# A change to a kernel

A Trainium2 kernel in raw Bass. Each change is traced through the code before it is run; then its result is given, and at the end why.

## The inputs

From the reference program:

~~~python
kernel_name = 'mk_decoder_postln_d1_seqx_r8_88cdb5'
~~~

The reference program's inputs, by name, type and shape:

~~~text
x: float32 [8, 256, 128]
ctx_1024: float32 [8, 512, 128]
L0_attn_ln_gamma: float32 [128]
L0_attn_ln_beta: float32 [128]
L0_attn_w_qkv: float32 [128, 3072]
L0_attn_w_out: float32 [1024, 128]
L0_attn_log_temp: float32 [1]
L0_xattn_Wq: float32 [128, 128]
L0_xattn_bq: float32 [128]
L0_xattn_Wk: float32 [128, 128]
L0_xattn_bk: float32 [128]
L0_xattn_Wv: float32 [128, 128]
L0_xattn_bv: float32 [128]
L0_xattn_ln_gamma: float32 [128]
L0_xattn_ln_beta: float32 [128]
L0_ffn_W1: float32 [512, 128]
L0_ffn_b1: float32 [512]
L0_ffn_W2: float32 [128, 512]
L0_ffn_b2: float32 [128]
~~~

## The kernel

This version passes the check below. Parts that the changes do not touch are left out, as marked.

~~~python
from contextlib import ExitStack
import numpy as np
import concourse.bass as bass
from concourse import mybir
F32, BF16 = mybir.dt.float32, mybir.dt.bfloat16
I16, U16, I32 = mybir.dt.int16, mybir.dt.uint16, mybir.dt.int32
ALU = mybir.AluOpType
ACT = mybir.ActivationFunctionType
AX = mybir.AxisListType
P = 128
B, N, D = 8, 256, 128
S = 512
HEADS, DH = 16, 64
INNER = HEADS * DH
TOK = B * N
TILES = TOK // P
OFFSET = 129.0
GROUPS = HEADS // 4
UNIT = 1024
BANK = 512
HID = 512
HC = HID // P
XHEADS = 16
XDH = D // XHEADS
EPS = 1e-5
TINY = 1e-8
STAGES = 4
KB = 512
FLOOR = -0.5 + 2.0 ** -16
GROW = float(np.nextafter(np.float32(127.25 / 127), np.float32(0)))
HALF_RANGE = float(np.float32(2 / 127.25))
FINE = 2.0 ** 14
WHOLE = 1.5 * 2.0 ** 23
def head_of(g, pos):
    return 4 * g + 2 * (pos % 2) + pos // 2
def decoder_layer(nc, x, ctx_in, at_g, at_b, w_qkv, w_out, log_temp, x_wq, x_bq, x_wk, x_bk, x_wv,
                  x_bv, x_g, x_b, w1, b1, w2, b2, out, m_dram, bv_dram, debug=None):
    ctx = ExitStack()
    sems = {}
    with ctx:
        ctx.enter_context(nc.allow_non_contiguous_dma(reason="small vectors"))
        mem = ctx.enter_context(nc.sbuf_tensor("mem", [P, 200 * KB], BF16))
        def at(kb, shape, dt):
            n = int(np.prod(shape)) * (2 if dt in (F32, I32) else 1)
            start = int(kb * KB)
            v = mem[:, start:start + n]
            if dt != BF16:
                v = v.bitcast(dt)
            if len(shape) > 1:
                names = "abcd"[:len(shape)]
                v = v.rearrange(f"p ({' '.join(names)}) -> p {' '.join(names)}",
                                **{c: s for c, s in zip(names[1:], shape[1:])})
            return v
        def sb(name, shape, dt=F32):
            return ctx.enter_context(nc.sbuf_tensor(name, shape, dt))
        ps = ctx.enter_context(nc.psum_tensor("ps", [P, 8, BANK], F32))
        def sem(name):
            if name not in sems:
                sems[name] = ctx.enter_context(nc.semaphore(name))
            return sems[name]
        x_in = at(0, [TILES, D], F32)
        xn = at(8, [TILES, D], F32)
# ... lines 63 to 85 left out
        FINE_RING = 3
# ... lines 87 to 105 left out
        def o_pair(bb, u):
            return o_fv[:, bb, u // 2, (u % 2) * UNIT:(u % 2 + 1) * UNIT]
        x_again = at(128, [TILES, D], F32)
        xm_again = at(136, [B, D], F32)
# ... lines 110 to 138 left out
        diag = fold1[:].bitcast(F32).rearrange("p (k x) n -> p k (x n)", x=2)
        shift = diag[:, 2:4].rearrange("p k n -> p (k n)")
        ident_g = diag[:, 1]
        run_o = sb("run_o", [P, 1, UNIT], BF16)
# ... lines 143 to 161 left out
        SUM_BANK = 6
        stats = at(199, [TILES, 6], F32)
        mv = at(199.5, [TILES, 2], F32)
        sd = sb("sd", [P, TILES])
        rsd = sb("rsd", [P, TILES])
        newton = at(199.75, [TILES], F32)
        var_eps = at(199.875, [TILES], F32)
        nmr = at(199.875, [TILES], F32)
        nmr0 = sb("nmr0", [P, TILES])
        d_max = sb("d_max", [P, 24])
# ... lines 172 to 191 left out
        def col(name):
            names.setdefault(name, len(names))
            assert len(names) <= 64
            return c[:, names[name]:names[name] + 1]
        block = ctx.enter_context(nc.Block())
        QKV_UNITS = 12
        QKV_MAX_DVE = (3, 7, 11)
        CODE_UNITS = GROUPS * QKV_UNITS
        QKV_CODE_DVE = (4, 9, 13, 19, 23, 26, 30, 34, 38, 41, 45)
        DOT_UNITS = 8
        DOT_MAX_DVE = (3, 7)
        HID_UNITS = [(2 * k + j, h) for k in range(HC // 2) for h in range(2) for j in range(2)]
        QKV_MAX_RING = 3
        QKV_RING = 3
        O_RING = 3
        DOT_RING = 4
        CODE_RING = 3
        LN_TURN = {"ln1": 0, "ln2": 1, "ln4": 2, "ln3": 0}
        def ln_sem(name, what):
            return sem(("ln3_" if name == "ln3" else "ln_") + what)
        def ln_count(name, q):
            return 4 * LN_TURN[name] + q + 1
        def rank(u, mine):
            return sum(1 for k in range(u + 1) if k in mine)
        def split(n, dve):
            return [u for u in range(n) if u not in dve], list(dve)
        @block.sync
        def _(sp):
            x_pairs = x.rearrange("b (p c) d -> p b (c d)", c=2)
            x_in_pairs = x_in.rearrange("p (b c) d -> p b (c d)", c=2)
            for q in range(4):
                batches = slice(2 * q, 2 * q + 2)
                sp.dma_start(x_in_pairs[:, batches], x_pairs[:, batches]).then_inc(sem(f"x_part{q}"), 16)
            sp.dma_start(w_qkv_f, w_qkv).then_inc(sem("w_loaded"), 16)
# ... lines 226 to 228 left out
            def stage_group(phase, grp, slot):
                sp.wait_ge(sem(f"dots_{phase}_unit"), 2 * grp + 2)
                sp.dma_start(stage[:, slot], qk_g[:, grp]).then_inc(sem(f"staged_{phase}{slot}"), 16)
# ... lines 232 to 239 left out
            def transpose_group(grp):
                slot = grp % FINE_RING
                sp.wait_ge(sem("fine"), 2 * grp + 6)
                sp.dma_start_transpose(
                    t_g[:, grp], fine_ring[slot].rearrange("p c n -> p (c n)").bitcast(BF16),
                ).then_inc(sem(f"transposed{slot}"), 16)
# ... lines 246 to 273 left out
            for q in range(4):
                sp.wait_ge(sem("y_ready"), q + 1)
                sp.wait_ge(sem("y_ready_act"), q + 1)
                sp.dma_start(out_v[:, 2 * q:2 * q + 2], y_pairs[:, 2 * q:2 * q + 2]).then_inc(sem("stored"), 16)
            sp.wait_ge(sem("stored"), 64)
        @block.gpsimd
        def _(pool):
            pl = nc.gpsimd
            count = [0]
            def link(ins):
                ins.then_inc(sem("pool_chain"), 1)
                count[0] += 1
                pool.wait_ge(sem("pool_chain"), count[0])
            pl.memset(ones[:], 1.0)
            pl.memset(ones_b[:], 1.0)
            pl.memset(ones_bf[:], 1.0)
            pl.memset(ident[:], 0.0)
            link(pl.memset(mask[:], float(1.0 / np.sqrt(XDH))))
            link(pl.affine_select(out=ident[:], in_=ident[:], compare_op=ALU.not_equal, fill=1.0,
                                  base=0, pattern=[[-1, P]], channel_multiplier=1))
            m3 = mask[:].rearrange("p (h e) -> p h e", h=XHEADS)
            link(pl.affine_select(out=m3, in_=m3, compare_op=ALU.is_ge, fill=0.0, base=0,
                                  pattern=[[-XDH, XHEADS], [0, XDH]], channel_multiplier=1))
            link(pl.affine_select(out=m3, in_=m3, compare_op=ALU.is_ge, fill=0.0, base=XDH - 1,
                                  pattern=[[XDH, XHEADS], [0, XDH]], channel_multiplier=-1))
            pl.memset(col("eps"), EPS)
            pl.memset(col("floor"), FLOOR)
            pl.memset(fine_c[:], FINE)
            pl.memset(s512[:], float(S))
            pl.tensor_scalar(ident_b[:], ident[:], 1.0, 0.0, ALU.mult, ALU.add).then_inc(sem("consts"), 1)
            pl.memset(ctx_sb[:, :, D:D + 1], 1.0).then_inc(sem("ctx_ones"), 1)
            pool.wait_ge(sem("lt_loaded"), 16)
            link(pl.tensor_scalar(col("lt"), lt[:], 88.0, -80.0, ALU.min, ALU.max))
            link(pl.tensor_scalar(k_i[:], col("lt"), float(np.log2(np.e)), 0.0, ALU.mult, ALU.add))
            link(pl.tensor_scalar(col("k"), k_i[:], 1.0, 0.0, ALU.mult, ALU.add))
            hi = 0.693359375
            lo = float(np.log(2.0) - hi)
            link(pl.tensor_scalar(col("khi"), col("k"), -hi, 0.0, ALU.mult, ALU.add))
            link(pl.tensor_tensor(col("r0"), col("lt"), col("khi"), ALU.add))
            link(pl.tensor_scalar(col("klo"), col("k"), -lo, 0.0, ALU.mult, ALU.add))
            link(pl.tensor_tensor(col("r"), col("r0"), col("klo"), ALU.add))
            link(pl.tensor_scalar(col("p"), col("r"), 1.0 / 40320, 1.0 / 5040, ALU.mult, ALU.add))
            for f in (720.0, 120.0, 24.0, 6.0, 2.0, 1.0, 1.0):
                link(pl.tensor_tensor(col("p"), col("p"), col("r"), ALU.mult))
                link(pl.tensor_scalar(col("p"), col("p"), 1.0, 1.0 / f, ALU.mult, ALU.add))
            link(pl.tensor_scalar(k_i[:], col("k"), 128.0, 127.0 * 128, ALU.mult, ALU.add))
            link(pl.tensor_scalar(col("2k"), k_i[:].bitcast(BF16), 1.0, 0.0, ALU.mult, ALU.add))
            pl.tensor_tensor(col("temp_raw"), col("p"), col("2k"), ALU.mult).then_inc(sem("temp_raw"), 1)
            link(pl.memset(pick[:], 0.0))
            pl.memset(pick[:, 15:16], 1.0)
            pl.memset(pick[:, 47:48], 1.0)
            link(pl.memset(minus[:], 0.0))
            link(pl.affine_select(out=minus[:], in_=minus[:], compare_op=ALU.not_equal, fill=-OFFSET,
                                  base=0, pattern=[[-1, 2 * B]], channel_multiplier=1))
            pl.affine_select(out=minus[:], in_=minus[:], compare_op=ALU.not_equal, fill=-OFFSET,
                             base=-32, pattern=[[-1, 2 * B]], channel_multiplier=1).then_inc(sem("ctx_ones"), 1)
            pool.wait_ge(sem("xbv_ready"), 1)
            rest = xbv_col
            for k in range(3):
                link(pl.tensor_scalar(xbv_bf[:, k], rest[:], 1.0, 0.0, ALU.mult, ALU.add))
                ins = pl.tensor_scalar(xbv_parts[:, k], xbv_bf[:, k], 1.0, 0.0, ALU.mult, ALU.add)
                if k < 2:
                    link(ins)
                    link(pl.tensor_tensor(xbv_rest[:], rest[:], xbv_parts[:, k], ALU.subtract))
                    rest = xbv_rest
            ins.then_inc(sem("xbv_parts"), 1)
            pool.sem_inc(sem("fine"), 4)
            def fine_unit(unit):
                grp, u = unit // 2, unit % 2
                slot = grp % FINE_RING
                if u == 0 and grp >= FINE_RING:
                    pool.wait_ge(sem(f"transposed{slot}"), 16 * (grp // FINE_RING))
                pool.wait_ge(sem("row_scale"), unit + 1)
                for pos in range(4):
                    ins = pl.tensor_scalar(fine_ring[slot][:, u, pos * N:(pos + 1) * N],
                                           e_ring[:, unit % 4, pos], r_now[:, unit % 4, pos:pos + 1], FLOOR,
                                           ALU.mult, ALU.add)
                ins.then_inc(sem("fine"), 1)
            for unit in range(B * DOT_UNITS):
                fine_unit(unit)
            def x1_beta(q):
                pool.wait_ge(sem("x1_part"), 4)
                pool.wait_ge(sem("x1_part_act"), 4)
                pl.tensor_tensor(x1b[:, 4 * q:4 * q + 4], x1[:, 4 * q:4 * q + 4],
                                 gb_x[:, 1:2].to_broadcast((P, 4, D)), ALU.add).then_inc(sem("x1b_ready"), 1)
            def gamma_n2(q):
                pool.wait_ge(sem("n2_ready"), q + 1)
                pl.tensor_tensor(t1[:, 4 * q:4 * q + 4], t2[:, 4 * q:4 * q + 4],
                                 gb_x[:, 0:1].to_broadcast((P, 4, D)), ALU.mult).then_inc(sem("n2_scaled"), 1)
            def x2_b2(q):
                pool.wait_ge(sem("x2_ready"), q + 1)
                pool.wait_ge(sem("x2_ready_act"), q + 1)
                pl.tensor_tensor(x2b[:, 4 * q:4 * q + 4], x2[:, 4 * q:4 * q + 4],
                                 b2_b.to_broadcast((P, 4, D)), ALU.add).then_inc(sem("x2b_ready"), 1)
            pool.wait_ge(sem("rows_again"), 48)
            for step, q in (
                    (x1_beta, 0), (x1_beta, 1), (x1_beta, 2), (gamma_n2, 0), (x1_beta, 3), (gamma_n2, 1),
                    (gamma_n2, 2), (x2_b2, 0), (x2_b2, 1), (gamma_n2, 3), (x2_b2, 2), (x2_b2, 3)):
                step(q)
            pool.wait_ge(sem("hid_inv"), 1)
            for h in range(2):
                cols = slice(h * UNIT, (h + 1) * UNIT)
                pl.tensor_scalar(hid_i[:, 2, cols], hid[:, 2, cols], col("inv"), 0.0, ALU.mult, ALU.add)\
                    .then_inc(sem("hid_i_pool"), 1)
        @block.tensor
        def _(pe):
            te = nc.tensor
            def mm(o_, l_, r_, start=True, stop=True):
                return te.matmul(o_, l_, r_, start=start, stop=stop)
            n_across = [0]
            def across_bf(bank):
                n_across[0] += 1
                pe.wait_ge(sem("diagonals"), n_across[0])
                mm(ps[:, bank, 0:P], ones_bf[:], diag_b[:, 0]).then_inc(sem("across"), 1)
            def across(bank, src, n):
                n_across[0] += 1
                pe.wait_ge(sem("diagonals"), n_across[0])
                for k in range(0, n, 4):
                    m = min(4, n - k)
                    last = mm(ps[:, bank + k // 4, 0:m * P],
                              ones[:], src[:, k:k + m].rearrange("p k n -> p (k n)"))
                last.then_inc(sem("across"), 1)
            def keep_clock(n, bank):
                for _ in range(2 * n):
                    mm(ps[:, bank, 0:P], ones_bf[:], ones_bf[:])
            pe.wait_ge(sem("consts"), 1)
            keep_clock(14, 6)
            across(7, diag6, 2)
            keep_clock(16, 6)
            for q in range(4):
                pe.wait_ge(sem("xn_ready"), q + 1)
                pe.wait_ge(sem("xn_act"), q + 1)
                for t in range(4 * q, 4 * q + 4):
                    last = te.transpose(ps[:, t // 4, (t % 4) * P:(t % 4 + 1) * P], xn[:, t], ident[:])
                if q % 2:
                    last.then_inc(sem("xnT_ps"), 1)
            pe.wait_ge(sem("xw_loaded"), 48)
            for k in range(2):
                last = te.transpose(ps[:, 7, (2 + k) * P:(3 + k) * P], xw_n[:, 1 + k], ident[:])
            last.then_inc(sem("xw_T_ps"), 1)
            keep_clock(36, 6)
            def gram_half(b, part):
                bank, pos = (6, 7, 6)[b // 3], b % 3
                for k in range(2 * part, 2 * part + 2):
                    last = mm(ps[:, bank, pos * (D + 1):(pos + 1) * (D + 1)], ctx_sb[:, 4 * b + k, 0:D],
                              ctx_sb[:, 4 * b + k], k == 0, k == 3)
                if part == 1 and b in (2, 5, 7):
                    last.then_inc(sem("gram_ps"), 1)
            pe.wait_ge(sem("xw_T"), 1)
            across(7, diag6[:, 2:4], 2)
            pe.wait_ge(sem("ctx_ones"), 1)
            pe.wait_ge(sem("ctx_loaded"), 16)
            for b in range(3):
                for part in range(2):
                    gram_half(b, part)
            GRAM_AT = (3, 5, 8, 10, 13, 15, 18, 20, 23, 25)
            def sums_of_ctx():
                te.transpose(ps[0:B, 7, 0:D], cs_col, ident[:])
                mm(ps[0:B, 7, D:2 * D], cs_col, xw_T[:, 1], True, False)
                mm(ps[0:B, 7, D:2 * D], s512[:], bkv[0:1, 1], False, True).then_inc(sem("sums_ps"), 1)
            def a1_main(half, b):
                mm(ps[:, 6 + half, b * P:(b + 1) * P], gram[:, 4 * half + b, 0:D], xw_T[:, 1], b == 0, False)
            def a1_bias(half):
                mm(ps[:, 6 + half, :], cs_T, bv_sel[:, 4 * half:4 * half + 4].rearrange("p b d -> p (b d)"),
                   False, True).then_inc(sem("a1_ps"), 1)
            def ctx_work(n):
                if n == GRAM_AT[0]:
                    pe.wait_ge(sem("wh_scale"), 1)
                if n == GRAM_AT[6]:
                    pe.wait_ge(sem("gram_ready"), 1)
                if n in GRAM_AT:
                    gram_half(3 + GRAM_AT.index(n) // 2, GRAM_AT.index(n) % 2)
                if n == 29:
                    pe.wait_ge(sem("gram_ready"), 3)
                    pe.wait_ge(sem("bias_rows"), 4)
                    sums_of_ctx()
                if n in (31, 32, 33, 34):
                    a1_main(0, n - 31)
# ... lines 452 to 461 left out
            def qkv_unit(gi, u, slot):
                for k in range(2):
                    if u < 8:
                        jj, kind, half = u // 4, (u // 2) % 2, u % 2
                        tok = half * UNIT + k * BANK
                        last = mm(ps[:, 2 * slot + k, :], w5[:, kind, gi, jj], hT_codes[:, tok:tok + BANK])
                    else:
                        last = mm(ps[:, 2 * slot + k, :], hT_t[:, gi, u - 8], w_v[:, k * BANK:(k + 1) * BANK])
                return last
            def free_slot(i, u, n, ring, dve, act_sem, dve_sem):
                acts, dves = split(n, dve)
                old = u - ring
                back = 1 if old < 0 else 0
                old %= n
                if old in dves:
                    pe.wait_ge(sem(dve_sem), (i + 1 - back) * len(dves) + rank(old, dves))
                else:
                    pe.wait_ge(sem(act_sem), (i + 1 - back) * len(acts) + rank(old, acts))
# ... lines 480 to 490 left out
            def kv_main(half):
                mm(ps[:, 6 + half, :], xw_T[:, 0], a1[:, 4 * half:4 * half + 4].rearrange("p b d -> p (b d)"),
                   True, False)
            def kv_bias(half):
                for b in range(4 * half, 4 * half + 4):
                    last = mm(ps[:, 6 + half, (b % 4) * P:(b % 4 + 1) * P], bk_sel[:, b], r2,
                              False, b % 4 == 3)
                last.then_inc(sem("kv_ps"), 1)
            def xm_half(half):
                mm(ps[:, 6 + half, :], xw_n[:, 0], kvm[:, 4 * half:4 * half + 4].rearrange("p b d -> p (b d)"),
                   True, False)
                mm(ps[:, 6 + half, :], ident[:], ident[:].rearrange("p (o d) -> p o d", o=1).to_broadcast((P, 4, D)),
                   False, True).then_inc(sem("xm_ps"), 1)
            def xbv_part(part):
                for b in range(4 * part, 4 * part + 4):
                    last = mm(ps[:, 6, b:b + 1], kvm[:, b], xbq_col[:])
                last.then_inc(sem("xbv_ps"), 1)
# ... lines 508 to 543 left out
            def dots_unit(u, slot):
                cq, st = u % 2, stage[:, u // 2]
                for pos in (0, 2, 1, 3):
                    part = slice(DH * (pos // 2), DH * (pos // 2) + DH)
                    last = mm(ps[:, 2 * slot + pos // 2, (pos % 2) * N:(pos % 2 + 1) * N],
                              st[part, pos % 2, cq * P:(cq + 1) * P], st[part, 2 + pos % 2, :])
                return last
            with pe.Fori(0, B) as b:
                for u in range(DOT_UNITS):
# ... lines 553 to 587 left out
            for grp in range(B * GROUPS):
# ... lines 589 to 595 left out
                for pj in range(2):
                    pair = 2 * g + pj
                    cols = slice(pj * N, (pj + 1) * N)
                    row = 2 * b + pair // 4
                    mm(ps[:, bank, cols], v_sums[:, (pair % 4) * P:(pair % 4 + 1) * P],
# ... lines 601 to 635 left out
            def transpose_x1(q):
                pe.wait_ge(sem("x1_part"), q + 1)
                pe.wait_ge(sem("x1_part_act"), q + 1)
                for t in range(4 * q, 4 * q + 4):
                    last = te.transpose(ps[:, 4 + t // 4, (t % 4) * P:(t % 4 + 1) * P], x1[:, t], ident[:])
                last.then_inc(sem("x1T_ps"), 1)
            def cross_attention(q):
                pe.wait_ge(sem("x1T_ready"), q + 1)
                rows = xbv_again[:, 2 * q:2 * q + 2].rearrange("k b (o d) -> k b o d", o=1)
                mm(ps[:, q].rearrange("p (b o d) -> p b o d", b=2, o=2), ones_b[:],
                   rows.to_broadcast((3, 2, 2, D)), True, False)
                for t in range(4 * q, 4 * q + 4):
                    last = mm(ps[:, t // 4, (t % 4) * P:(t % 4 + 1) * P], x1T[:, t * P:(t + 1) * P],
                              xm_again[:, t // 2], False, t % 4 == 3)
                last.then_inc(sem("att_ps"), 1)
# ... lines 651 to 688 left out
        def _(act):
# ... lines 690 to 699 left out
            def sqrt_of(name):
                act.wait_ge(sem(name + "_var"), 1)
                sc.activation(sd[:], mv[:, :, 1], ACT.Sqrt, bias=col("eps"), scale=1.0)\
                    .then_inc(sem(name + "_sd"), 1)
                act.wait_ge(sem("bkv_loaded"), 32)
            act.wait_ge(sem("consts"), 1)
            sc.activation(col("warm"), col("eps"), ACT.Sqrt)
            def bias_rows(first, end):
                for b in range(first, end):
                    sc.activation(bv_sel[:, b], bkv[:, 1], ACT.Copy, scale=ident[0:B, b:b + 1])
                    ins = sc.activation(bk_sel[:, b], bkv[:, 0], ACT.Copy, scale=ident[0:B, b:b + 1])
                ins.then_inc(sem("bias_rows"), 1)
# ... lines 712 to 714 left out
            for q in range(4):
                for t in range(4 * q + 2, 4 * q + 4):
                    ins = sc.activation(xn[:, t], x_in[:, t], ACT.Identity, scale=rsd[:, t:t + 1], bias=nmr0[:, t:t + 1])
                ins.then_inc(sem("xn_act"), 1)
            act.wait_ge(sem("gb_codes"), 1)
# ... lines 720 to 726 left out
            def gram_eviction(part):
                b0, nb = 3 * part, (3, 3, 2)[part]
                act.wait_ge(sem("gram_ps"), part + 1)
                sc.activation(gram[:, b0:b0 + nb].rearrange("p b d -> p (b d)"), ps[:, (6, 7, 6)[part], 0:nb * (D + 1)],
                              ACT.Copy).then_inc(sem("gram_ready"), 1)
# ... lines 732 to 770 left out
                def batch(i, first):
                    for k, u in enumerate(acts):
                        act.wait_ge(sem(f"{phase}_max_unit"), i * n + u + 1 + prime)
                        act.wait_ge(sem(f"{phase}_folded"), i * len(acts) + k + 1)
                        s = 2 * (u % ring)
                        sc.activation(run_max[:, k] if first and k < 2 else abs_t[:, k % 3],
                                      ps[:, s:s + 2].rearrange("p a n -> p (a n)"),
                                      ACT.Abs, scale=scale).then_inc(sem(f"{phase}_max_act"), 1)
# ... lines 779 to 828 left out
            def late_integers():
                act.wait_ge(sem("late_max"), 4)
                for last in range(B * GROUPS - FINE_RING, B * GROUPS):
                    act.wait_ge(sem(f"transposed{last % FINE_RING}"), 16 + 16 * (last // FINE_RING))
                sc.activation(w_out_i.rearrange("p j d -> p (j d)"), w_out_f.rearrange("p j d -> p (j d)"), ACT.Copy,
                              scale=i4[:, 3:4]).then_inc(sem("w_out_i"), 1)
                sc.activation(w1_i.rearrange("p j d -> p (j d)"), w1_f.rearrange("p j d -> p (j d)"), ACT.Copy,
                              scale=i2w[:, 0:1]).then_inc(sem("mlp_i"), 1)
                sc.activation(w2_i, w2_f, ACT.Copy, scale=i2w[:, 1:2]).then_inc(sem("mlp_i"), 1)
# ... lines 838 to 867 left out
            def sqrt_part(name, q):
                act.wait_ge(ln_sem(name, "var"), ln_count(name, q))
                sc.activation(sd[:, 4 * q:4 * q + 4], mv[:, 4 * q:4 * q + 4, 1], ACT.Sqrt, bias=col("eps"),
                              scale=1.0).then_inc(ln_sem(name, "sd"), 1)
            def x1T_part(q):
                act.wait_ge(sem("x1T_ps"), q + 1)
                sc.activation(x1T[:, q * BANK:(q + 1) * BANK], ps[:, 4 + q, :], ACT.Copy).then_inc(sem("x1T_ready"), 1)
            def norm2(q):
                act.wait_ge(ln_sem("ln2", "shift"), ln_count("ln2", q))
                for t in range(4 * q, 4 * q + 4):
                    ins = sc.activation(t2[:, t], ps[:, t // 4, (t % 4) * P:(t % 4 + 1) * P], ACT.Identity,
                                        scale=rsd[:, t:t + 1], bias=nmr[:, t:t + 1])
                ins.then_inc(sem("n2_ready"), 1)
            def norm_act(name, dst, src, q, done):
                act.wait_ge(ln_sem(name, "shift"), ln_count(name, q))
                for t in range(4 * q + 2, 4 * q + 4):
                    ins = sc.activation(dst[:, t], src[:, t], ACT.Identity, scale=rsd[:, t:t + 1], bias=nmr[:, t:t + 1])
                ins.then_inc(sem(done), 1)
            def norm1(q):
                norm_act("ln1", x1, xr, q, "x1_part_act")
            def norm3(q):
                norm_act("ln3", x2, t3, q, "x2_ready_act")
            def norm4(q):
                norm_act("ln4", y_out, xr, q, "y_ready_act")
            def sqrt1(q):
                sqrt_part("ln1", q)
            def sqrt2(q):
                sqrt_part("ln2", q)
            def sqrt3(q):
                sqrt_part("ln3", q)
            for step, q in (
                    (sqrt1, 0), (sqrt1, 1), (norm1, 0), (norm1, 1), (sqrt1, 2), (x1T_part, 0), (sqrt1, 3), (norm1, 2),
                    (x1T_part, 1), (norm1, 3), (x1T_part, 2), (sqrt2, 0), (norm2, 0), (sqrt2, 1), (norm2, 1),
                    (x1T_part, 3), (sqrt2, 2), (sqrt3, 0), (norm2, 2), (norm3, 0), (sqrt3, 1), (sqrt2, 3), (norm3, 1),
                    (norm2, 3), (sqrt3, 2), (norm3, 2), (sqrt3, 3), (norm3, 3)):
                step(q)
            sc.activation(col("warm"), col("eps"), ACT.Gelu)
# ... lines 905 to 916 left out
            for h in range(2):
                for hc in (1, 3):
                    cols = slice(h * UNIT, (h + 1) * UNIT)
                    sc.activation(hid_i[:, hc, cols], hid[:, hc, cols], ACT.Copy, scale=col("inv"))\
                        .then_inc(sem("hid_i_act"), 1)
            def sqrt4(q):
                sqrt_part("ln4", q)
# ... lines 924 to 926 left out
        def _(dve):
            ve = nc.vector
            count = [0]
            def link(ins):
                ins.then_inc(sem("dve_chain"), 1)
                count[0] += 1
                dve.wait_ge(sem("dve_chain"), count[0])
            def ts(o_, i_, s1, s2, op0, op1=None):
                if op1 is None:
                    return ve.tensor_scalar(o_, i_, s1, None, op0)
                return ve.tensor_scalar(o_, i_, s1, s2, op0, op1)
            def absmax(o_, i_):
                return ve.tensor_reduce(o_, i_, AX.X, ALU.max, apply_absolute_value=True)
            def across(vals, n, dg, bank, res, grown=0):
                across_send(vals, n, dg, grown)
                across_take(n, bank, res)
            n_taken = [0]
            def across_send(vals, n, dg, grown=0):
                for k in range(n):
                    ins = ts(dg[:, k], ident[:], vals[:, k:k + 1], GROW if k < grown else 1.0, ALU.mult, ALU.mult)
                ins.then_inc(sem("diagonals"), 1)
            def across_bf(bank, value, spread):
                ve.scalar_tensor_tensor(diag_b[:, 0], spread, value, diag_b[:, 0], ALU.mult, ALU.max)\
                    .then_inc(sem("diagonals"), 1)
                across_take(1, bank, col("x"))
            def across_take(n, bank, res):
                n_taken[0] += 1
                dve.wait_ge(sem("across"), n_taken[0])
                for k in range(0, n, 4):
                    m = min(4, n - k)
                    ins = ve.tensor_reduce(res[:, k:k + m],
                                           ps[:, bank + k // 4, 0:m * P].rearrange("p (k n) -> p k n", n=P),
                                           AX.X, ALU.max)
                link(ins)
            def scale_of(grown, n, s_out, inv_out, factor=HALF_RANGE, over=float(0x7F000000), done=None):
                bits = s_out.bitcast(I32)
                link(ts(s_out, grown, factor, TINY * GROW * HALF_RANGE, ALU.mult, ALU.max))
                link(ts(bits, bits, 0x7F800000, None, ALU.bitwise_and))
                ins = ts(inv_out.bitcast(I32), bits, -1.0, over, ALU.mult, ALU.add)
                if done is None:
                    link(ins)
                else:
                    ins.then_inc(sem(done), 1)
                    dve.wait_ge(sem(done), 1)
            def numerator(name):
                ts(col("n_" + name), col(name).bitcast(I32), float(0x3F800000), None, ALU.add)
                return ts(col("k_" + name), col(name), HALF_RANGE, None, ALU.mult)
            def norm(dst, src, t):
                return ts(dst[:, t], src[:, t], mv[:, t, 0:1], rsd[:, t:t + 1], ALU.subtract, ALU.mult)
            dve.wait_ge(sem("consts"), 1)
            def stats0(q):
                dve.wait_ge(sem(f"x_part{q}"), 16)
                for t in range(4 * q, 4 * q + 4):
                    ins = ve.bn_stats(stats[:, t], x_in[:, t])
                ins.then_inc(sem("ln0_stats"), 1)
# ... lines 982 to 988 left out
            for q in range(4):
                dve.wait_ge(sem("ln0_stats"), q + 1)
                for t in range(4 * q, 4 * q + 4):
                    ins = ve.bn_aggr(mv[:, t], stats[:, t])
            ins.then_inc(sem("ln0_var"), 1)
            dve.wait_ge(sem("ln0_var"), 1)
            ts(var_eps[:], mv[:, :, 1], EPS, None, ALU.add)
            across_take(2, 7, x6)
            dve.wait_ge(sem("ln0_sd"), 1)
            link(ve.reciprocal(rsd[:], sd[:]))
            link(ve.tensor_tensor(newton[:], rsd[:], rsd[:], ALU.mult))
            link(ve.tensor_tensor(newton[:], newton[:], var_eps[:], ALU.mult))
            link(ts(newton[:], newton[:], -0.5, 1.5, ALU.mult, ALU.add))
            link(ve.tensor_tensor(rsd[:], rsd[:], newton[:], ALU.mult))
            ve.scalar_tensor_tensor(nmr0[:], mv[:, :, 0], -1.0, rsd[:], ALU.mult, ALU.mult).then_inc(sem("ln0_shift"), 1)
            for q in range(4):
                for t in range(4 * q, 4 * q + 2):
# ... lines 1006 to 1022 left out
            def h_codes(half):
                cols = slice(half * UNIT, (half + 1) * UNIT)
                ts(hT_i[:, cols], hT[:, cols], i4[:, 3:4], FLOOR, ALU.mult, ALU.add).then_inc(sem("hT_i"), 1)
                dve.wait_ge(sem("hT_i"), half + 1)
                ve.tensor_copy(hT_codes[:, cols], hT_i[:, cols]).then_inc(sem("hT_codes"), 1)
            def w_piece(k):
                dve.wait_ge(sem("w_qkv_i"), k + 1)
                ve.tensor_copy(w_codes[:, k * INNER:(k + 1) * INNER], w_qkv_i[:, k * INNER:(k + 1) * INNER])\
                    .then_inc(sem("w_codes"), 1)
# ... lines 1032 to 1051 left out
            EARLY = 1
# ... lines 1053 to 1095 left out
            def kv_mask(half):
                dve.wait_ge(sem("kv_ps"), half + 1)
                ve.tensor_tensor(kvm[:, 4 * half:4 * half + 4],
                                 ps[:, 6 + half].rearrange("p (b d) -> p b d", d=D),
                                 mask[:].rearrange("p (o d) -> p o d", o=1).to_broadcast((P, 4, D)),
                                 ALU.mult).then_inc(sem("kv_ready"), 1)
# ... lines 1102 to 1140 left out
            for k in range(2):
                ins = ts(shift[:, k * P:(k + 1) * P], ones[:], col("f_qt"), col("s_dots"), ALU.mult, ALU.mult)
            link(ins)
            dve.wait_ge(sem("xbv_rows"), 1)
            dve.sem_inc(sem("y_ready_u"), 1)
            def codes(unit, heads):
                half, k, bank = unit // 2 % 2, unit % 2, 2 * (unit % CODE_RING)
                for pos in heads:
                    ins = ve.tensor_tensor_reduce(
                        y_ring[:, unit % 4, pos], ps[:, bank + pos // 2, (pos % 2) * N:(pos % 2 + 1) * N], shift,
                        col("g_dots"), -3.0e38, ALU.add, ALU.max, row_max[:, half, 4 * k + pos:4 * k + pos + 1])
                if heads[-1] == 3:
                    ins.then_inc(sem("y_ready_u"), 1)
            def minus_max(unit):
                half, k = unit // 2 % 2, unit % 2
                dve.wait_ge(sem("y_ready_u"), unit + 5)
                ts(neg_max[:, unit % 4], row_max[:, half, 4 * k:4 * k + 4], col("ns_dots"), None, ALU.mult)\
                    .then_inc(sem("neg_max"), 1)
            def row_reciprocal(grp, half):
                dve.wait_ge(sem("exp_done"), 2 * grp + 6)
                ve.reciprocal(row_inv[:, half], ps[:, SUM_BANK + grp % 2, grp // 2 * 8:grp // 2 * 8 + 8])\
                    .then_inc(sem("row_inv"), 1)
            def row_scale(grp, half):
                dve.wait_ge(sem("row_inv"), grp + 3)
                ts(r_now[:, 2 * half:2 * half + 2].rearrange("p u h -> p (u h)"), row_inv[:, half], FINE, None,
                   ALU.mult).then_inc(sem("row_scale"), 2)
            def step(grp, half, new, old):
                if new:
                    dve.wait_ge(sem("dots_codes_unit"), 2 * grp + 4 + 2 * STAGES)
                    if old:
                        dve.wait_ge(sem("exp_done"), 2 * grp + 3)
                    codes(2 * grp + 2, (0, 1))
                dve.wait_ge(sem("y_ready_u"), 2 * grp + 6)
                ts(neg_max[:, 2 * half:2 * half + 2].rearrange("p u h -> p (u h)"), row_max[:, half],
                   col("ns_dots"), None, ALU.mult).then_inc(sem("neg_max"), 2)
                if new:
                    codes(2 * grp + 2, (2, 3))
                if old:
                    row_reciprocal(grp - 1, 1 - half)
                if new:
                    codes(2 * grp + 3, (0,))
                if old:
                    row_scale(grp - 1, 1 - half)
                if new:
                    codes(2 * grp + 3, (1, 2, 3))
# ... lines 1186 to 1228 left out
                    dve.wait_ge(sem("w_out_i"), 1)
                    ve.tensor_copy(w_out_codes, w_out_i).then_inc(sem("w_out_codes"), 1)
                if grp == 22:
                    dve.wait_ge(sem("mlp_i"), 2)
                    ve.tensor_copy(w1_n, w1_i)
                    link(ts(ident_g, ident[:], GROW, None, ALU.mult))
                if grp == 23:
                    ve.tensor_copy(w2_n, w2_i).then_inc(sem("mlp_codes"), 1)
            def fold_o(nth):
                dve.wait_ge(sem("o_abs"), nth + 1)
                if nth == 0:
                    return
                if nth > 1:
                    dve.wait_ge(sem("o_folded"), nth - 1)
                ve.tensor_tensor(run_o[:, 0], abs_o[0] if nth == 1 else run_o[:, 0], abs_o[nth % 4], ALU.max)\
                    .then_inc(sem("o_folded"), 1)
            for grp in range(B * GROUPS):
                bb, h, g = grp // 8, (grp // 4) % 2, grp % 4
                dve.wait_ge(sem(f"transposed{grp % FINE_RING}"), 16 + 16 * (grp // FINE_RING))
                if grp in (2, 3):
                    dve.wait_ge(sem("fine"), B * DOT_UNITS + 4)
                if grp >= 4:
                    dve.wait_ge(sem("av_group"), grp - 3)
                ts(t_codes[grp % 4], t_b[:, bb, h, g], col("g_fine"), FLOOR + OFFSET, ALU.mult, ALU.add)\
                    .then_inc(sem("t_codes"), 1)
                late_weights(grp)
                if grp % 2 == 1 and grp >= 5:
                    fold_o((grp - 5) // 2)
            fold_o(2 * B - 2)
            dve.wait_ge(sem("o_folded"), 2 * B - 2)
            link(ve.tensor_reduce(col("m"), run_o[:, 0], AX.X, ALU.max))
            link(ts(diag_b[:, 0], ident_b[:], col("m"), None, ALU.mult))
            last_bank = 2 * ((2 * B - 1) % O_RING)
            dve.wait_ge(sem("av_group"), B * GROUPS)
            absmax(d_max[:, 0:1], ps[:, last_bank:last_bank + 2].rearrange("p a n -> p (a n)"))\
                .then_inc(sem("o_last"), 1)
            dve.wait_ge(sem("o_last"), 1)
            across_bf(6, d_max[:, 0:1], ident_g)
            scale_of(col("x"), 1, col("s_o"), col("g_o"), factor=col("k_s_av"), over=col("n_s_av"), done="o_scale")
            link(ts(col("s_ow"), col("s_o"), s4[:, 3:4], None, ALU.mult))
            link(numerator("s_ow"))
            dve.wait_ge(sem("o_read"), 2 * B)
            def o_ints(bb):
                ts(o_iv[:, bb, 0], o_fv[:, bb, 0], col("g_o"), FLOOR, ALU.mult, ALU.add).then_inc(sem("o_i"), 1)
            def o_even(bb):
                dve.wait_ge(sem("o_i"), bb + 1)
                ve.tensor_copy(o_cv[:, bb, 0], o_iv[:, bb, 0]).then_inc(sem("o_codes"), 1)
            def o_odd(bb):
                dve.wait_ge(sem("o_i_act"), bb + 1)
                ve.tensor_copy(o_cv[:, bb, 1], o_iv[:, bb, 1]).then_inc(sem("o_codes_odd"), 1)
            for bb in range(B // 2):
                o_ints(bb)
                if bb:
                    o_odd(bb - 1)
                o_even(bb)
            o_odd(B // 2 - 1)
            for q in range(4):
                dve.wait_ge(sem("proj_bank"), q + 1)
                ins = absmax(d_max[:, q:q + 1], ps[:, q, :])
            link(ins)
            link(ve.tensor_reduce(col("m"), d_max[:, 0:4], AX.X, ALU.max))
            across(col("m"), 1, diag, 4, col("x"), 1)
            scale_of(col("x"), 1, col("s_proj"), col("g_proj"), factor=col("k_s_ow"), over=col("n_s_ow"), done="proj_scale")
            dve.wait_ge(sem("x_again"), 16)
            dve.wait_ge(sem("rows_again"), 48)
            def quarter(q):
                return slice(4 * q, 4 * q + 4)
            def tile_stats(q, src, name):
                for t in range(4 * q, 4 * q + 4):
                    ins = ve.bn_stats(stats[:, t], src(t))
                ins.then_inc(ln_sem(name, "stats"), 1)
            def moments(name, q):
                dve.wait_ge(ln_sem(name, "stats"), ln_count(name, q))
                for t in range(4 * q, 4 * q + 4):
                    ins = ve.bn_aggr(mv[:, t], stats[:, t])
                ins.then_inc(ln_sem(name, "var"), 1)
            def factor(name, q):
                dve.wait_ge(ln_sem(name, "sd"), ln_count(name, q))
                ve.reciprocal(rsd[:, quarter(q)], sd[:, quarter(q)]).then_inc(ln_sem(name, "rsd"), 1)
            def normalise(name, dst, src, q, done):
                for t in range(4 * q, 4 * q + 2):
                    ins = norm(dst, src, t)
                ins.then_inc(sem(done), 1)
            def shift_of(name, q):
                dve.wait_ge(ln_sem(name, "rsd"), ln_count(name, q))
                ve.scalar_tensor_tensor(nmr[:, quarter(q)], mv[:, quarter(q), 0], -1.0, rsd[:, quarter(q)],
                                        ALU.mult, ALU.mult).then_inc(ln_sem(name, "shift"), 1)
            def residual(q):
                dve.wait_ge(sem("p_i"), q + 1)
                ve.scalar_tensor_tensor(xr[:, quarter(q)], p_i[:, quarter(q)], col("s_proj"),
                                        x_again[:, quarter(q)], ALU.mult, ALU.add).then_inc(sem("xr"), 1)
            def stats1(q):
                dve.wait_ge(sem("xr"), q + 1)
                tile_stats(q, lambda t: xr[:, t], "ln1")
            def moments1(q):
                moments("ln1", q)
            def factor1(q):
                factor("ln1", q)
            def norm1(q):
                normalise("ln1", x1, xr, q, "x1_part")
            def stats2(q):
                dve.wait_ge(sem("att_ps"), q + 1)
                tile_stats(q, lambda t: ps[:, t // 4, (t % 4) * P:(t % 4 + 1) * P], "ln2")
            def moments2(q):
                moments("ln2", q)
            def factor2(q):
                factor("ln2", q)
            def shift1(q):
                shift_of("ln1", q)
            def shift2(q):
                shift_of("ln2", q)
            def shift3(q):
                shift_of("ln3", q)
            def shift4(q):
                shift_of("ln4", q)
            def sum3(q):
                dve.wait_ge(sem("n2_scaled"), q + 1)
                dve.wait_ge(sem("x1b_ready"), q + 1)
                ve.tensor_tensor(t3[:, quarter(q)], t1[:, quarter(q)], x1b[:, quarter(q)], ALU.add)\
                    .then_inc(sem("t3"), 1)
            def stats3(q):
                dve.wait_ge(sem("t3"), q + 1)
                tile_stats(q, lambda t: t3[:, t], "ln3")
            def moments3(q):
                moments("ln3", q)
            def factor3(q):
                factor("ln3", q)
            def norm3(q):
                normalise("ln3", x2, t3, q, "x2_ready")
            def extremes(q):
                dve.wait_ge(sem("x2_ready"), q + 1)
                dve.wait_ge(sem("x2_ready_act"), q + 1)
                x2f = x2[:, quarter(q)].rearrange("p t d -> p (t d)")
                ve.tensor_reduce(m8[:, 0, q:q + 1], x2f, AX.X, ALU.max)
                ve.tensor_reduce(m8[:, 1, q:q + 1], x2f, AX.X, ALU.min, negate=True).then_inc(sem("x2_m"), 1)
            for step, q in (
                    (residual, 0), (residual, 1), (stats1, 0), (stats1, 1), (moments1, 0), (moments1, 1),
                    (residual, 2), (factor1, 0), (factor1, 1), (shift1, 0), (stats1, 2), (shift1, 1),
                    (residual, 3), (moments1, 2), (norm1, 0), (factor1, 2), (stats1, 3), (shift1, 2), (moments1, 3),
                    (norm1, 1), (factor1, 3), (norm1, 2), (shift1, 3), (norm1, 3), (stats2, 0), (moments2, 0), (factor2, 0), (shift2, 0), (stats2, 1),
                    (moments2, 1), (factor2, 1), (shift2, 1), (stats2, 2), (sum3, 0), (moments2, 2),
                    (stats3, 0), (factor2, 2), (moments3, 0), (sum3, 1), (factor3, 0), (shift2, 2),
                    (stats3, 1), (shift3, 0), (stats2, 3), (moments3, 1), (moments2, 3), (norm3, 0), (factor3, 1),
                    (factor2, 3), (shift3, 1), (shift2, 3), (extremes, 0), (norm3, 1), (sum3, 2),
                    (stats3, 2), (extremes, 1), (moments3, 2), (sum3, 3), (factor3, 2), (stats3, 3), (shift3, 2),
                    (moments3, 3), (norm3, 2), (factor3, 3), (extremes, 2), (shift3, 3), (norm3, 3), (extremes, 3)):
                step(q)
            dve.wait_ge(sem("x2_m"), 4)
            def affine(name, src_max, bank, s_out):
                across(src_max, 2, diag, bank, x2c[:])
                link(ve.tensor_tensor(col("range"), x2c[:, 0:1], x2c[:, 1:2], ALU.add))
                link(ts(s_out, col("range"), 1.0 / 255, TINY, ALU.mult, ALU.max))
                ve.reciprocal(col("inv"), s_out).then_inc(sem(name + "_inv"), 1)
                dve.wait_ge(sem(name + "_inv"), 1)
            def zero_point():
                link(ts(gb_i[:, 0:1], x2c[:, 1:2], col("inv"), None, ALU.mult))
                link(ts(col("zp"), gb_i[:, 0:1], -128.0, -128.0, ALU.add, ALU.max))
                link(ts(col("zp"), col("zp"), 127.0, None, ALU.min))
                ts(col("lo"), col("zp"), -1.0, -128.0, ALU.mult, ALU.add)
                link(ts(col("hi"), col("zp"), -1.0, 127.0, ALU.mult, ALU.add))
            link(ve.tensor_reduce(m2[:], m8[:, :, 0:4], AX.X, ALU.max))
            affine("x2", m2, 4, col("s_x2"))
            zero_point()
            ts(col("s_x2w1"), col("s_x2"), s2w[:, 0:1], None, ALU.mult)
            for h in range(2):
                half = slice(8 * h, 8 * h + 8)
                dve.wait_ge(sem("x2_i"), h + 1)
                ts(x2_c[:, half], x2_i[:, half], col("lo"), col("hi"), ALU.max, ALU.min).then_inc(sem("x2_codes"), 1)
            for h in range(2):
                dve.wait_ge(sem("x2T_ps"), h + 1)
                ve.tensor_copy(x2T[:, h * UNIT:(h + 1) * UNIT], ps[:, 6 + h].bitcast(BF16)).then_inc(sem("x2T"), 1)
            for u in range(2 * HC):
                dve.wait_ge(sem("gelu_done"), u + 1)
                hc, h = HID_UNITS[u]
                part = hid[:, hc, h * UNIT:(h + 1) * UNIT]
                ve.tensor_reduce(m8[:, 0, u:u + 1], part, AX.X, ALU.max)
                ins = ve.tensor_reduce(m8[:, 1, u:u + 1], part, AX.X, ALU.min, negate=True)
                if u < 2 * HC - 1:
                    ins.then_inc(sem("x2_m"), 1)
            link(ins)
            link(ve.tensor_reduce(m2[:], m8[:], AX.X, ALU.max))
            affine("hid", m2, 4, col("s_hid"))
            def hid_first(h):
                cols = slice(h * UNIT, (h + 1) * UNIT)
                ts(hid_i[:, 0, cols], hid[:, 0, cols], col("inv"), None, ALU.mult).then_inc(sem("hid_i"), 1)
            def hid_codes(h):
                cols = slice(h * UNIT, (h + 1) * UNIT)
                for hc in (0, 2, 1, 3):
                    if hc == 0:
                        dve.wait_ge(sem("hid_i"), h + 1)
                    elif hc == 2:
                        dve.wait_ge(sem("hid_i_pool"), h + 1)
                    else:
                        dve.wait_ge(sem("hid_i_act"), 2 * h + 1 + hc // 2)
                    ts(hid_c[:, hc, cols], hid_i[:, hc, cols], col("lo"), col("hi"), ALU.max, ALU.min)\
                        .then_inc(sem("hid_codes"), 1)
            hid_first(0)
            zero_point()
            ts(col("s_hw2"), col("s_hid"), s2w[:, 1:2], None, ALU.mult)
            hid_codes(0)
            hid_first(1)
            hid_codes(1)
            def output(q):
                dve.wait_ge(sem("x2b_ready"), q + 1)
                dve.wait_ge(sem("mlp_ps"), q + 1)
                ve.scalar_tensor_tensor(xr[:, quarter(q)], ps[:, q].rearrange("p (t d) -> p t d", d=D),
                                        col("s_hw2"), x2b[:, quarter(q)], ALU.mult, ALU.add).then_inc(sem("y_sum"), 1)
            def stats4(q):
                dve.wait_ge(sem("y_sum"), q + 1)
                tile_stats(q, lambda t: xr[:, t], "ln4")
            def moments4(q):
                moments("ln4", q)
            def factor4(q):
                factor("ln4", q)
            def norm4(q):
                normalise("ln4", y_out, xr, q, "y_ready")
            for step, q in (
                    (output, 0), (output, 1), (stats4, 0), (stats4, 1), (moments4, 0), (output, 2),
                    (moments4, 1), (factor4, 0), (stats4, 2), (shift4, 0), (factor4, 1), (output, 3), (shift4, 1),
                    (moments4, 2), (norm4, 0), (stats4, 3), (factor4, 2), (moments4, 3), (shift4, 2), (norm4, 1),
                    (factor4, 3), (norm4, 2), (shift4, 3), (norm4, 3)):
                step(q)
_INS = ["x", "ctx_1024", "L0_attn_ln_gamma", "L0_attn_ln_beta", "L0_attn_w_qkv", "L0_attn_w_out",
        "L0_attn_log_temp", "L0_xattn_Wq", "L0_xattn_bq", "L0_xattn_Wk", "L0_xattn_bk", "L0_xattn_Wv",
        "L0_xattn_bv", "L0_xattn_ln_gamma", "L0_xattn_ln_beta", "L0_ffn_W1", "L0_ffn_b1", "L0_ffn_W2",
        "L0_ffn_b2"]
def kernel(**inputs):
# ... lines 1456 to 1459 left out
    for name in _INS:
        a = np.ascontiguousarray(inputs[name])
        arrays[f"in_{name}"] = a
        args.append(nc.dram_tensor(f"in_{name}", a.shape, mybir.dt.from_np(a.dtype), kind="ExternalInput").ap())
    out = nc.dram_tensor("out_0", (B, N, D), F32, kind="ExternalOutput").ap()
    m_dram = nc.dram_tensor("xattn_matrix", (P, B, D), F32).ap()
    bv_dram = nc.dram_tensor("xattn_row", (3 * B, D), BF16).ap()
    decoder_layer(nc, *args, out, m_dram, bv_dram)
    r = run_bass_kernel_spmd(nc, [arrays], core_ids=[0])
    return r.results[0]["out_0"]
~~~

## The check

Each version is built for the chip and then run in the instruction-level simulator with its race detector on. The run must end, and the outputs must be finite and agree with the reference within bounds. A version can fail by a data race, a semaphore race, a deadlock, NaN or inf, wrong values, a read of memory that it has not written, or a refusal by the build. The simulator fills memory that was never written with NaN and refuses most reads of bytes that still belong to an earlier tile. The race detector takes semaphore waits and drains, with what follows from them, as order. Queue order serves between TensorE's matmuls and transposes, except in the row-tile case below; on another engine it does not order a compute instruction's write after an earlier compute instruction's read, whatever the distance. It also counts as data races, when nothing orders them, two engines on one PSUM bank and 32-partition quadrant, reads included; two matmuls from different row tiles of one tiling mode into one bank and quadrant; and two Pool instructions in which different Q7 cores both read or both write the same 16 partitions, the cores being counted from each operand's start partition. A wait on an engine's compute instruction covers its earlier compute instructions. Most reads of SBUF or PSUM bytes last written under another tensor's name are refused, padding included.

## Change 1, to the kernel above

~~~diff
--- before.py
+++ after.py
@@ -351,6 +351,18 @@
                 ins.then_inc(sem("fine"), 1)
             for unit in range(B * DOT_UNITS):
                 fine_unit(unit)
+            def rows_of(q):
+                return slice(4 * q, 4 * q + 4)
+            def shift_of(name, q):
+                pool.wait_ge(ln_sem(name, "rsd"), ln_count(name, q))
+                link(pl.tensor_tensor(nmr[:, rows_of(q)], mv[:, rows_of(q), 0], rsd[:, rows_of(q)], ALU.mult))
+                pl.tensor_scalar(nmr[:, rows_of(q)], nmr[:, rows_of(q)], -1.0, 0.0, ALU.mult, ALU.add)                    .then_inc(ln_sem(name, "shift"), 1)
+            def shift1(q):
+                shift_of("ln1", q)
+            def shift2(q):
+                shift_of("ln2", q)
+            def shift3(q):
+                shift_of("ln3", q)
             def x1_beta(q):
                 pool.wait_ge(sem("x1_part"), 4)
                 pool.wait_ge(sem("x1_part_act"), 4)
@@ -367,8 +379,10 @@
                                  b2_b.to_broadcast((P, 4, D)), ALU.add).then_inc(sem("x2b_ready"), 1)
             pool.wait_ge(sem("rows_again"), 48)
             for step, q in (
-                    (x1_beta, 0), (x1_beta, 1), (x1_beta, 2), (gamma_n2, 0), (x1_beta, 3), (gamma_n2, 1),
-                    (gamma_n2, 2), (x2_b2, 0), (x2_b2, 1), (gamma_n2, 3), (x2_b2, 2), (x2_b2, 3)):
+                    (shift1, 0), (shift1, 1), (shift1, 2), (shift1, 3), (x1_beta, 0), (x1_beta, 1),
+                    (shift2, 0), (x1_beta, 2), (shift2, 1), (gamma_n2, 0), (x1_beta, 3), (gamma_n2, 1),
+                    (shift2, 2), (gamma_n2, 2), (shift3, 0), (shift2, 3), (x2_b2, 0), (shift3, 1),
+                    (gamma_n2, 3), (x2_b2, 1), (shift3, 2), (x2_b2, 2), (shift3, 3), (x2_b2, 3)):
                 step(q)
             pool.wait_ge(sem("hid_inv"), 1)
             for h in range(2):
@@ -1306,6 +1320,7 @@
                 dve.wait_ge(ln_sem(name, "sd"), ln_count(name, q))
                 ve.reciprocal(rsd[:, quarter(q)], sd[:, quarter(q)]).then_inc(ln_sem(name, "rsd"), 1)
             def normalise(name, dst, src, q, done):
+                dve.wait_ge(ln_sem(name, "rsd"), ln_count(name, q))
                 for t in range(4 * q, 4 * q + 2):
                     ins = norm(dst, src, t)
                 ins.then_inc(sem(done), 1)
@@ -1333,12 +1348,6 @@
                 moments("ln2", q)
             def factor2(q):
                 factor("ln2", q)
-            def shift1(q):
-                shift_of("ln1", q)
-            def shift2(q):
-                shift_of("ln2", q)
-            def shift3(q):
-                shift_of("ln3", q)
             def shift4(q):
                 shift_of("ln4", q)
             def sum3(q):
@@ -1363,15 +1372,15 @@
                 ve.tensor_reduce(m8[:, 1, q:q + 1], x2f, AX.X, ALU.min, negate=True).then_inc(sem("x2_m"), 1)
             for step, q in (
                     (residual, 0), (residual, 1), (stats1, 0), (stats1, 1), (moments1, 0), (moments1, 1),
-                    (residual, 2), (factor1, 0), (factor1, 1), (shift1, 0), (stats1, 2), (shift1, 1),
-                    (residual, 3), (moments1, 2), (norm1, 0), (factor1, 2), (stats1, 3), (shift1, 2), (moments1, 3),
-                    (norm1, 1), (factor1, 3), (norm1, 2), (shift1, 3), (norm1, 3), (stats2, 0), (moments2, 0), (factor2, 0), (shift2, 0), (stats2, 1),
-                    (moments2, 1), (factor2, 1), (shift2, 1), (stats2, 2), (sum3, 0), (moments2, 2),
-                    (stats3, 0), (factor2, 2), (moments3, 0), (sum3, 1), (factor3, 0), (shift2, 2),
-                    (stats3, 1), (shift3, 0), (stats2, 3), (moments3, 1), (moments2, 3), (norm3, 0), (factor3, 1),
-                    (factor2, 3), (shift3, 1), (shift2, 3), (extremes, 0), (norm3, 1), (sum3, 2),
-                    (stats3, 2), (extremes, 1), (moments3, 2), (sum3, 3), (factor3, 2), (stats3, 3), (shift3, 2),
-                    (moments3, 3), (norm3, 2), (factor3, 3), (extremes, 2), (shift3, 3), (norm3, 3), (extremes, 3)):
+                    (residual, 2), (factor1, 0), (factor1, 1), (stats1, 2),
+                    (residual, 3), (moments1, 2), (norm1, 0), (factor1, 2), (stats1, 3), (moments1, 3),
+                    (norm1, 1), (factor1, 3), (norm1, 2), (norm1, 3), (stats2, 0), (moments2, 0), (factor2, 0), (stats2, 1),
+                    (moments2, 1), (factor2, 1), (stats2, 2), (sum3, 0), (moments2, 2),
+                    (stats3, 0), (factor2, 2), (moments3, 0), (sum3, 1), (factor3, 0),
+                    (stats3, 1), (stats2, 3), (moments3, 1), (moments2, 3), (norm3, 0), (factor3, 1),
+                    (factor2, 3), (extremes, 0), (norm3, 1), (sum3, 2),
+                    (stats3, 2), (extremes, 1), (moments3, 2), (sum3, 3), (factor3, 2), (stats3, 3),
+                    (moments3, 3), (norm3, 2), (factor3, 3), (extremes, 2), (norm3, 3), (extremes, 3)):
                 step(q)
             dve.wait_ge(sem("x2_m"), 4)
             def affine(name, src_max, bank, s_out):
~~~

### Trace

**Step 1. The diff by hunk.**
- Pool, definitions: `rows_of`, `shift_of` and `shift1/2/3`. Each shift waits on `rsd`, does a linked `tensor_tensor` from `mv[..., 0]` and `rsd` into `nmr`, then an in-place `tensor_scalar` by -1.0 that increments `shift`.
- Pool, step list: twelve shifts inserted; `(gamma_n2, 3)` now precedes `(x2_b2, 1)`.
- DVE, `normalise`: gains a wait on `rsd` at `ln_count(name, q)`.
- DVE, definitions: `shift1/2/3` removed; `shift_of` and `shift4` stay.
- DVE, step list: twelve shifts removed, the rest in the same order.

**Step 2. Are the Pool instructions legal and equal in value?** `nmr`, `mv` and `rsd` are SBUF float32. Each operand is [128, 4]: `nmr[:, 4q:4q+4]`, `mv[:, 4q:4q+4, 0]` with step 2, `rsd[:, 4q:4q+4]`. None is in PSUM, which the Trainium skill's GPSIMD page forbids. The result is -(mean × rsd), equal to the old (mean × -1) × rsd, since negation is exact. `nmr` shares bytes with `var_eps` at 199.875, both views of `mem`; `var_eps` was last read in the linked newton chain on DVE, before any `ln_rsd`. Values and bytes are sound.

**Step 3. Does the second Pool instruction see the first?** The GPSIMD page says consecutive Pool instructions are no barrier. `link(...)` increments `pool_chain` and waits for the running count, so the product has landed before the in-place multiply. Both start at partition 0, so each core stays on its own partitions. The next quarter touches other columns.

**Step 4. Does Pool read finished `mv` and `rsd`?** `pool.wait_ge(ln_sem(name, "rsd"), ln_count(name, q))` asks for 1..4 in ln1, 5..8 in ln2, and 1..4 of `ln3_rsd`. DVE issues `factor1` 0..3, then `factor2` 0..3, in that order. `factor` waited for `sd`, which ACT raised after `var`, so `bn_aggr` is covered too.

**Step 5. Can DVE overwrite `mv` or `rsd` while Pool still reads them?** This is the serious question, since shift and moments no longer share an engine.
- ln1 to ln2, q=0: `moments2(0)` follows `stats2(0)`, which waits `att_ps` ≥ 1. That needs `x1T_ready` ≥ 1, from `x1T_part(0)`, from `x1T_ps`, from `transpose_x1(0)` waiting `x1_part_act` ≥ 1, from ACT `norm1(0)`, which waited `ln_shift` ≥ 1. Pool's reads are over. For q=3 all counts are 4.
- ln2 to ln3, q=2: `moments3(2)` follows `sum3(2)`, waiting `n2_scaled` ≥ 3; `gamma_n2(2)` waited `n2_ready` ≥ 3, after ACT `norm2(2)` waited `ln_shift` ≥ 7.
- ln3 to ln4, q=3: `extremes(3)` waits `x2_ready_act` ≥ 4, after ACT `norm3(3)` waited `ln3_shift` ≥ 4. `moments4`, `factor4` and `shift4` come later.

The `rsd` writes follow `moments` through `var` and `sd`, so they inherit these chains.

**Step 6. Can `nmr` be overwritten under an ACT read?** `shift2(q)` waits `ln_rsd` ≥ 5+q, which lies after `att_ps` ≥ q+1 and hence after ACT `norm1(q)`. `shift3(q)` lies after `n2_scaled`, so after `norm2(q)`. DVE's `shift4(q)` lies after `x2_ready_act` = 4. All three handovers hold.

**Step 7. What did the removed DVE waits protect?** DVE `norm` reads `rsd`, formerly guarded by the wait in `shift_of`; the new line in `normalise` restores it. Before, `norm1(0)` also stood after `shift1(1)`'s wait of 2; now `moments1(2)` waits `ln_stats` ≥ 3, covering `stats1(2)`, issued after `factor1(1)`. `norm1(1)` likewise stands after `ln_stats` ≥ 4, covering `factor1(2)`. Reuse of `stats` columns in `stats2(q)` and `stats3(q)` is ordered by `att_ps` and `n2_scaled`, which lie past the earlier `var`. The DVE reads of `mv` and `rsd` in `norm1(q)` precede `moments2(q)` through `x1_part`, on which the transposes wait.

**Step 8. Do mixed increments make a semaphore race?** `ln_shift` gets 1..8 from Pool and 9..12 from DVE. `shift4(0)` is issued after `x2_ready_act` ≥ 4, which follows Pool's `shift3(3)`; that comes after `shift2(3)` on Pool. So no DVE increment can stand in for one of Pool's eight. `ln3_shift` has Pool alone.

**Step 9. Do the three queues deadlock?** The opening Pool wait, `rows_again` ≥ 48, is one that DVE itself passed before `residual(0)`.
- First trips: `factor1(0)`, `factor1(1)` feed Pool's `shift1(0)`, `shift1(1)`; ACT passes `norm1(0)`, `norm1(1)`, then `sqrt1(2)` for `factor1(2)`. ACT's `x1T_part(0)` needs DVE `norm1(0)`, issued before `factor1(2)`. `sqrt1(3)` needs `moments1(3)`, issued after `factor1(2)`. Pool finishes four shifts before `x1_beta(0)` needs `x1_part` = 4.
- Middle: Pool's `shift2(0)` needs `sqrt2(0)`, after `x1T_part(2)`. `gamma_n2(0)` and `gamma_n2(1)` then free `sum3(0)` and `sum3(1)`. `shift2(2)` needs `factor2(2)`, after `sum3(0)`, already fed. `gamma_n2(2)` needs `norm2(2)`, after `sqrt3(0)`, which needs `moments3(0)`; DVE has it next after `factor2(2)`. `shift3(0)` needs `factor3(0)`, after `sum3(1)`.
- `shift2(3)` needs `factor2(3)`, after DVE `norm3(0)` and `factor3(1)`; ACT has `sqrt3(1)` and `sqrt2(3)` before `norm3(1)`. `x2_b2(0)` needs `norm3(0)` on both engines.
- The swap: ACT runs `norm3(1)`, then `norm2(3)`; `shift3(1)` precedes `gamma_n2(3)` on Pool, so `n2_ready` reaches 4. `sum3(3)` then runs.
- Last: `factor3(2)` needs `sqrt3(2)`, after `norm2(3)`. `x2_b2(1)` needs `norm3(1)`; `shift3(2)` frees ACT `norm3(2)` and `sqrt3(3)`, hence `factor3(3)`. `x2_b2(2)` needs DVE `norm3(2)`, issued before `factor3(3)`. `shift3(3)` ends it.

Every wait has a producer that can proceed.

**Step 10. Swap and PSUM.** `x2_b2(1)` only moves later; `gamma_n2(3)` keeps its own `n2_ready` ≥ 4. The placements of `t1` and `x2b` are left out, so an alias cannot be checked. In PSUM, ACT `norm2(q)` reads bank q only after DVE's `stats2(q)`, through `var`, `sd`, `rsd`, Pool and `shift`.

**Step 11. Forecast.** No fault was found on the printed lines. The riskiest new access is Pool's read of `mv` and `rsd` quarters that DVE rewrites for the next norm; `dve.wait_ge(sem("att_ps"), q + 1)` closes ln1, and `dve.wait_ge(sem("n2_scaled"), q + 1)` closes ln2. The residual doubt is the unseen buffer layout behind the swapped Pool steps. A pass is expected.

Verdict before the run: it passes the check (chance of passing: 92 in 100).

### Result

The version passed the check. It also gave the right result on a Trainium2 chip.

## Why change 1 passed

A near version failed with a data race:

~~~text
RaceCondition: Single-core race (core 0)
READ(rsd) without proper synchronization with prior op WRITE(rsd) which is DVE instruction #1045, but this READ is only synchronized with DVE instructions through #1042.
Prior Instruction I-5511 : DVE Reciprocal wait:S[ln_sd]>=4 out=[dt.float32@rsd_set+12:[[16, 128], [1, 4]]] in=[dt.float32@sd_set+12:[[16, 128], [1, 4]]]  update:S[ln_rsd]++1
[cut]
~~~

From that version to this one:

~~~diff
--- before.py
+++ after.py
@@ -1321,4 +1321,5 @@
                 ve.reciprocal(rsd[:, quarter(q)], sd[:, quarter(q)]).then_inc(ln_sem(name, "rsd"), 1)
             def normalise(name, dst, src, q, done):
+                dve.wait_ge(ln_sem(name, "rsd"), ln_count(name, q))
                 for t in range(4 * q, 4 * q + 2):
                     ins = norm(dst, src, t)
~~~

The place where it could most easily have broken is `norm1(3)` on DVE. Its two tiles read `rsd` columns that `factor1(3)` writes, and the new order runs `(factor1, 3), (norm1, 2), (norm1, 3)`. In the passing kernel `(shift1, 3)` stood between, and its `shift_of` waited on `ln_rsd`. With the shifts on Pool that DVE wait is gone; the line `dve.wait_ge(ln_sem(name, "rsd"), ln_count(name, q))` in `normalise` replaces it, asking for 4.

The near version lacks just that line. Its message names the write: the reciprocal waiting `S[ln_sd]>=4`, at `rsd_set+12`, DVE #1045. The message as cut does not name the reader; DVE `norm1(3)` is likely. The limit #1042 fits: the last `bn_aggr` of `moments1(3)` is known through `ln_sd`, then come the two instructions of `norm1(1)`, then #1045.

The deciding rule is in the check's statement and the message: waits give order, while DVE queue order does not carry a read past an earlier write. The Trainium skill's VectorE page also says that the drain does not make a same-engine read-after-write safe, but measured that one intervening DVE op removes the stale read. Two stand between here; the near version on a chip is not run.

The trace in hindsight. The forecast was right. Step 7 decided it: it found the DVE read of `rsd` left without the removed wait and named the new line that restores it. It worked through `norm1(0)` and `norm1(1)`, which other waits cover anyway, and did not single out `norm1(3)`, where the line is indispensable. Step 10 rested on left-out placements of `t1` and `x2b`; the pass settles that doubt for the check, and the chip run gave the right result.

To carry over. When instructions move from one engine to another, list the waits that leave with them and find every later reader on the old engine that relied on those waits, such as a DVE read of a DVE result.
